# A change to a kernel

A Trainium2 kernel in raw Bass. Each change is traced through the code before it is run; then its result is given, and at the end why.

## The inputs

From the reference program:

~~~python
kernel_name = 'mk_dlrm_tower_d1_rec_r8_2a03e6'
~~~

The reference program's inputs, by name, type and shape:

~~~text
r_dense_features: float32 [2048, 128]
ids: int32 [2048, 26]
tbl_0: float32 [1000, 128]
tbl_1: float32 [1000, 128]
tbl_2: float32 [125000, 128]
tbl_3: float32 [1000, 128]
tbl_4: float32 [12500, 128]
tbl_5: float32 [1250, 128]
tbl_6: float32 [1000, 128]
tbl_7: float32 [12500, 128]
tbl_8: float32 [1000, 128]
tbl_9: float32 [1000, 128]
tbl_10: float32 [1250, 128]
tbl_11: float32 [1250, 128]
tbl_12: float32 [1000, 128]
tbl_13: float32 [1000, 128]
tbl_14: float32 [1250, 128]
tbl_15: float32 [1000, 128]
tbl_16: float32 [1250, 128]
tbl_17: float32 [1000, 128]
tbl_18: float32 [1000, 128]
tbl_19: float32 [1250, 128]
tbl_20: float32 [1250, 128]
tbl_21: float32 [12500, 128]
tbl_22: float32 [1250, 128]
tbl_23: float32 [1000, 128]
tbl_24: float32 [12500, 128]
tbl_25: float32 [1000, 128]
W_top1: float32 [479, 512]
b_top1: float32 [512]
W_top2: float32 [512, 256]
b_top2: float32 [256]
W_top3: float32 [256, 1]
~~~

## The kernel

This version passes the check below.

~~~python
import concourse.bass as bass
from concourse import mybir
from contextlib import ExitStack
NUM_HOT = 8
def dlrm_tower(nc, ids, dense, tables, ident, hot_ids, hot_tables, hot_rows, pick, w1, b1, w2, b2, w3, out):
    fp32 = mybir.dt.float32
    fp32r = mybir.dt.float32r
    fp16 = mybir.dt.float16
    i32 = mybir.dt.int32
    ALU = mybir.AluOpType
    ACT = mybir.ActivationFunctionType
    P = 128
    TURNS = ids.shape[0] // 2
    NC = len(tables)
    NH = len(hot_tables)
    NR = NC + 1
    NF = NR + NH
    D = dense.shape[2]
    NJ = NF - 1
    HALF_K = 16
    SB = 2 * P
    HP_ROWS, HC = hot_rows.shape
    SLOTS = 4
    N1, N2 = w1.shape[1], w2.shape[1]
    C1, C2 = N1 // P, N2 // P
    PIECES, FILL = pair_pieces(NF)
    ZC = len(FILL)
    GROUPS = (NR + 3) // 4
    GATHERED = 16 * NC
    MOVED = 16 * len(PIECES)
    RELUS = C1 + C2
    assert NH == 8 and SLOTS == 4 and GROUPS == 5 and C1 == 4 and C2 == 2 and NR + NH == 27
    FRONTS = [("hot", 0), ("hot", 1), ("rows", 0, 0), ("hot", 2), ("rows", 0, 1), ("hot", 3), ("rows", 0, 2),
              ("hot", 4), ("rows", 0, 3), ("hot", 5), ("rows", 0, 4), ("hot", 6), ("hot", 7)]
    TILE1 = [("rows", 1, g) for g in range(GROUPS)]
    FRONT = (len(FRONTS) + GROUPS) // 2
    STEPS = (FRONTS + TILE1[:2] + [("gram", 0, 0)] + TILE1[2:4] + [("gram", 0, 1)] + TILE1[4:]
             + [("layer", "1a"), ("layer", "1b"), ("dense",), ("gram", 1, 0), ("layer", "2"),
                ("gram", 1, 1), ("layer", "3")])
    LAST_STEPS = (FRONTS + [("gram", 0, 0), ("gram", 0, 1)] + TILE1
                  + [("gram", 1, 0), ("gram", 1, 1), ("layer", "1a"), ("layer", "1b"), ("dense",),
                     ("layer", "2"), ("layer", "3")])
    ctx = ExitStack()
    with ctx:
        def sb(name, shape, dt=fp32):
            return ctx.enter_context(nc.sbuf_tensor(name, shape, dt))
        def sem(name):
            return ctx.enter_context(nc.semaphore(name))
        idx = [sb(f"idx{t}", [P, NC], i32) for t in range(2)]
        rows = [sb(f"rows{t}", [P, NR, D]) for t in range(2)]
        feats = sb("feats", [D, 2, P, NF])
        dense_hi = sb("dense_hi", [D, 4, 2, 32], fp32r)
        dense_lo = sb("dense_lo", [D, 4, 2, 32], fp32r)
        gram = sb("gram", [P, NJ * SB])
        pairs = sb("pairs", [P, ZC, SB])
        pairs_hi = sb("pairs_hi", [P, ZC, SB], fp32r)
        pairs_lo = sb("pairs_lo", [P, ZC, SB], fp32r)
        h1 = sb("h1", [P, C1, SB])
        h2 = h1[:, 0:C2, :]
        ident_sb = sb("ident_sb", [P, P])
        w1_hi = sb("w1_hi", [P, ZC + 1, N1], fp32r)
        w1_lo = sb("w1_lo", [P, ZC + 1, N1], fp32r)
        w2_sb = sb("w2_sb", [P, C1, N2])
        w3_sb = sb("w3_sb", [P, C2])
        b1_sb = sb("b1_sb", [P, C1])
        b2_sb = sb("b2_sb", [P, C2])
        hot_hi = sb("hot_hi", [P, NH, HC, D], fp32r)
        hot_lo = sb("hot_lo", [P, NH, HC, D], fp32r)
        onehot = [sb(f"onehot{n}", [P, HC, SB], fp32r) for n in range(SLOTS)]
        hot_rows_sb = sb("hot_rows_sb", [P, HC])
        hot_ids_sb = sb("hot_ids_sb", [NH, TURNS * SB], fp16)
        pick_sb = sb("pick_sb", [NH, NH], fp16)
        y = gram[64:65, 0:TURNS * SB]
        raw = [gram[0:HP_ROWS, n * HC * D:(n + 1) * HC * D] for n in range(SLOTS)]
        raw_w1 = h1[:, :, :].rearrange("p c n -> p (c n)")
        raw_ids = gram[0:NH, SLOTS * HC * D:SLOTS * HC * D + TURNS * SB].bitcast(i32)
        psum = ctx.enter_context(nc.psum_tensor("psum", [P, 8, 512], fp32))
        FP, GP, HP, IP = (0, 1), (2, 3), (4, 5), (6, 7)
        idx_in = [sem(f"idx_in{t}") for t in range(2)]
        dense_in = [sem(f"dense_in{t}") for t in range(2)]
        gathered = [sem(f"gathered{t}") for t in range(2)]
        raw_in = [sem(f"raw_in{n}") for n in range(SLOTS)]
        ids_in = sem("ids_in")
        consts_in = sem("consts_in")
        weights_in = sem("weights_in")
        raw_w1_in = sem("raw_w1_in")
        w1_rounded = sem("w1_rounded")
        w1_split = sem("w1_split")
        pairs_rounded = sem("pairs_rounded")
        pairs_split = sem("pairs_split")
        dense_rounded = sem("dense_rounded")
        hot_rounded = sem("hot_rounded")
        hot_split = sem("hot_split")
        ids_cast = sem("ids_cast")
        spread = sem("spread")
        compared = sem("compared")
        front = [sem(f"front{b}") for b in range(2)]
        front_out = [sem(f"front_out{b}") for b in range(2)]
        gram_done = [sem(f"gram_done{h}") for h in range(2)]
        gram_out = [sem(f"gram_out{h}") for h in range(2)]
        pairs_in = sem("pairs_in")
        mlp_a = sem("mlp_a")
        mlp_b = sem("mlp_b")
        relu_out = sem("relu_out")
        dense_out = sem("dense_out")
        y_out = sem("y_out")
        stored = sem("stored")
        tile_begun = sem("tile_begun")
        block = ctx.enter_context(nc.Block())
        def front_use(*use):
            n = (FRONTS + TILE1).index(use)
            return n % 2, n // 2 + 1
        def wait_front(eng, sems, s, *use):
            b, n = front_use(*use)
            eng.wait_ge(sems[b], FRONT * s + n)
        def wait_transposed(eng, s, t):
            wait_front(eng, front, s, "rows", t, GROUPS - 1)
        def copy_gram(eng, copy, h, s, t, first):
            dst = gram[0:NJ, :].rearrange("i (j s t h k) -> i j s t h k", j=NJ, s=4, t=2, h=2)
            if t == 0 and not first:
                eng.wait_ge(pairs_in, MOVED * s)
            eng.wait_ge(gram_done[h], 2 * s + t + 1)
            for q in range(4):
                copy(dst[:, :, q, t, h, :],
                     psum[32 * q:32 * q + NJ, GP[h], 0:HALF_K * NJ].rearrange(
                         "i (k j) -> i j k", j=NJ)).then_inc(gram_out[h], 1)
        W1_HALVES = ((0, 2), (2, 4))
        @block.sync
        def _(sp):
            def load_ids(s):
                for t in range(2):
                    sp.wait_ge(gathered[t], GATHERED * s)
                    sp.dma_start(idx[t][:, :], ids[2 * s + t, :, :]).then_inc(idx_in[t], 16)
            def load_dense(s):
                for t in range(2):
                    wait_transposed(sp, s - 1, t)
                    sp.dma_start(rows[t][:, 0, :], dense[2 * s + t, :, :]).then_inc(dense_in[t], 16)
            def move_pairs(s):
                for h in range(2):
                    sp.wait_ge(gram_out[h], 8 * (s + 1))
                for c, p0, n, j0, w in PIECES:
                    sp.dma_start(pairs[p0:p0 + n * w, c, :],
                                 gram[0:n, (j0 - 1) * SB:(j0 - 1 + w) * SB].rearrange(
                                     "i (j b) -> i j b", j=w)).then_inc(pairs_in, 16)
            def load_w1(half):
                a, b = W1_HALVES[half]
                sp.dma_start(raw_w1.rearrange("p (c n) -> p c n", n=N1),
                             w1.rearrange("(c p) n -> p c n", p=P)[:, a:b, :]).then_inc(raw_w1_in, 16)
            for t in range(2):
                sp.dma_start(idx[t][:, :], ids[t, :, :]).then_inc(idx_in[t], 16)
            sp.dma_start(raw_ids, hot_ids).then_inc(ids_in, 16)
            sp.dma_start(pick_sb[:, :], pick).then_inc(consts_in, 16)
            sp.dma_start(hot_rows_sb[0:HP_ROWS, :], hot_rows).then_inc(consts_in, 16)
            sp.dma_start(ident_sb[:, :], ident).then_inc(consts_in, 16)
            for f in range(NH):
                if f >= SLOTS:
                    sp.wait_ge(hot_split, f - SLOTS + 1)
                sp.dma_start(raw[f % SLOTS], hot_tables[f].rearrange("(p c) d -> p (c d)", c=HC)
                             ).then_inc(raw_in[f % SLOTS], 16)
                if f == SLOTS - 1:
                    for t in range(2):
                        sp.dma_start(rows[t][:, 0, :], dense[t, :, :]).then_inc(dense_in[t], 16)
                    load_w1(0)
                    sp.dma_start(w2_sb[:, :, :], w2.rearrange("(c p) n -> p c n", p=P)).then_inc(weights_in, 16)
                    sp.dma_start(w3_sb[:, :], w3).then_inc(weights_in, 16)
                    sp.dma_start(b1_sb[:, :], b1).then_inc(weights_in, 16)
                    sp.dma_start(b2_sb[:, :], b2).then_inc(weights_in, 16)
            load_ids(1)
            sp.wait_ge(w1_split, 1)
            load_w1(1)
            load_dense(1)
            move_pairs(0)
            with sp.Fori(2, TURNS) as s:
                load_ids(s)
                load_dense(s)
                move_pairs(s - 1)
            move_pairs(TURNS - 1)
            sp.wait_ge(y_out, TURNS)
            sp.dma_start(out, y).then_inc(stored, 16)
            sp.wait_ge(stored, 16)
        @block.gpsimd
        def _(pool):
            def turn(s, first):
                for t in range(2):
                    pool.wait_ge(idx_in[t], 16 * (s + 1))
                    if not first:
                        wait_transposed(pool, s - 1, t)
                    pool.sem_inc(tile_begun, 1)
                    for f in range(NC):
                        pool.indirect_dma_start(
                            out=rows[t][:, f + 1, :], out_offset=None, in_=tables[f],
                            in_offset=bass.IndirectOffsetOnAxis(ap=idx[t][:, f:f + 1], axis=0),
                        ).then_inc(gathered[t], 16)
            turn(0, True)
            with pool.Fori(1, TURNS) as s:
                turn(s, False)
        @block.vector
        def _(dve):
            def compare(s, f, first):
                dve.wait_ge(spread, NH * s + f - f % 2 + 2)
                if f >= SLOTS:
                    wait_front(dve, front, s, "hot", f - SLOTS)
                elif not first:
                    wait_front(dve, front, s - 1, "hot", f + NH - SLOTS)
                ids_b = psum[0:HP_ROWS, IP[f // 2 % 2], (f % 2) * SB:(f % 2 + 1) * SB]
                nc.vector.tensor_tensor(
                    onehot[f % SLOTS][0:HP_ROWS, :, :],
                    ids_b.rearrange("p (o b) -> p o b", o=1).to_broadcast([HP_ROWS, HC, SB]),
                    hot_rows_sb[0:HP_ROWS, :].rearrange("p (c o) -> p c o", o=1).to_broadcast(
                        [HP_ROWS, HC, SB]),
                    ALU.is_equal).then_inc(compared, 1)
            def copy(o, x):
                return nc.vector.tensor_copy(o, x)
            def rest(f):
                dve.wait_ge(hot_rounded, f + 1)
                nc.vector.tensor_tensor(hot_lo[0:HP_ROWS, f, :, :].rearrange("p c d -> p (c d)"), raw[f % SLOTS],
                                        hot_hi[0:HP_ROWS, f, :, :].rearrange("p c d -> p (c d)").bitcast(fp32),
                                        ALU.subtract).then_inc(hot_split, 1)
            def rest_of_w1(half):
                a, b = W1_HALVES[half]
                dve.wait_ge(w1_rounded, half + 1)
                nc.vector.tensor_tensor(w1_lo[:, a:b, :].rearrange("p c n -> p (c n)"), raw_w1,
                                        w1_hi[:, a:b, :].rearrange("p c n -> p (c n)").bitcast(fp32),
                                        ALU.subtract).then_inc(w1_split, 1)
            def rest_of_pairs(s):
                for c in range(ZC):
                    dve.wait_ge(pairs_rounded, ZC * s + c + 1)
                    nc.vector.tensor_tensor(pairs_lo[0:FILL[c], c, :], pairs[0:FILL[c], c, :],
                                            pairs_hi[0:FILL[c], c, :].bitcast(fp32),
                                            ALU.subtract).then_inc(pairs_split, 1)
            def rest_of_dense(s):
                dve.wait_ge(dense_rounded, s + 1)
                nc.vector.tensor_tensor(dense_lo[:, :, :, :].rearrange("d s t k -> d t s k"),
                                        feats[:, :, :, 0].rearrange("d t (s k) -> d t s k", s=4),
                                        dense_hi[:, :, :, :].bitcast(fp32).rearrange("d s t k -> d t s k"),
                                        ALU.subtract).then_inc(dense_out, 1)
            def turn(s, first, last):
                for f in range(SLOTS, NH):
                    if first:
                        rest(f)
                    compare(s, f, first)
                if first:
                    rest_of_w1(0)
                else:
                    rest_of_pairs(s - 1)
                if last:
                    copy_gram(dve, copy, 1, s, 0, first)
                    copy_gram(dve, copy, 1, s, 1, first)
                    rest_of_dense(s)
                    return
                for f in (0, 1):
                    compare(s + 1, f, False)
                copy_gram(dve, copy, 1, s, 0, first)
                for f in (2, 3):
                    compare(s + 1, f, False)
                if first:
                    rest_of_w1(1)
                rest_of_dense(s)
                copy_gram(dve, copy, 1, s, 1, first)
            dve.wait_ge(ids_in, 16)
            nc.vector.tensor_copy(hot_ids_sb[:, :], raw_ids).then_inc(ids_cast, 1)
            dve.wait_ge(consts_in, 16 * 3)
            for f in range(SLOTS):
                rest(f)
                compare(0, f, True)
            turn(0, True, False)
            with dve.Fori(1, TURNS - 1) as s:
                turn(s, False, False)
            turn(TURNS - 1, False, True)
            rest_of_pairs(TURNS - 1)
        @block.scalar
        def _(act):
            def copy(o, x):
                return nc.scalar.activation(o, x, ACT.Copy)
            def round_hot(f):
                act.wait_ge(raw_in[f % SLOTS], 16 * (f // SLOTS + 1))
                copy(hot_hi[0:HP_ROWS, f, :, :].rearrange("p c d -> p (c d)"), raw[f % SLOTS]).then_inc(hot_rounded, 1)
            def round_w1(half):
                a, b = W1_HALVES[half]
                act.wait_ge(raw_w1_in, 16 * (half + 1))
                copy(w1_hi[:, a:b, :].rearrange("p c n -> p (c n)"), raw_w1).then_inc(w1_rounded, 1)
            def round_pairs(s):
                act.wait_ge(pairs_in, MOVED * (s + 1))
                for c in range(ZC):
                    copy(pairs_hi[0:FILL[c], c, :], pairs[0:FILL[c], c, :]).then_inc(pairs_rounded, 1)
            def copy_hot(s, f):
                b, n = front_use("hot", f)
                act.wait_ge(front[b], FRONT * s + n)
                copy(feats[:, :, :, NR + f].rearrange("d t n -> d (t n)"),
                     psum[:, FP[b], 0:SB]).then_inc(front_out[b], 1)
            def copy_rows(s, t, g, first):
                w = min(4, NR - 4 * g)
                b, n = front_use("rows", t, g)
                act.wait_ge(front[b], FRONT * s + n)
                if g == 0 and not first:
                    act.wait_ge(dense_out, s)
                copy(feats[:, t, :, 4 * g:4 * g + w],
                     psum[:, FP[b], 0:w * P].rearrange("d (f n) -> d n f", f=w)).then_inc(front_out[b], 1)
            def round_dense(s):
                for t in range(2):
                    wait_front(act, front_out, s, "rows", t, 0)
                copy(dense_hi[:, :, :, :].rearrange("d s t k -> d t s k"),
                     feats[:, :, :, 0].rearrange("d t (s k) -> d t s k", s=4)).then_inc(dense_rounded, 1)
            def relu(dst, bias, bank, chunks):
                for n, c in enumerate(chunks):
                    nc.scalar.activation(dst[:, c, :], psum[:, bank, n * SB:(n + 1) * SB], ACT.Relu,
                                         bias=bias[:, c:c + 1]).then_inc(relu_out, 1)
            def layer1a(s):
                act.wait_ge(mlp_a, 2 * s + 1)
                relu(h1, b1_sb, HP[0], (0, 1))
            def layer1b(s):
                act.wait_ge(mlp_b, 2 * s + 1)
                relu(h1, b1_sb, HP[1], (2, 3))
            def layer2(s):
                act.wait_ge(mlp_a, 2 * s + 2)
                relu(h2, b2_sb, HP[0], (0, 1))
            def layer3(s):
                act.wait_ge(mlp_b, 2 * s + 2)
                copy(y[:, bass.ds(s * SB, SB)], psum[0:1, HP[1], 0:SB]).then_inc(y_out, 1)
            layers = {"1a": layer1a, "1b": layer1b, "2": layer2, "3": layer3}
            def turn(s, steps, first):
                for kind, *n in steps:
                    if kind == "hot":
                        if first and n[0] >= SLOTS - 1 and n[0] < NH - 1:
                            round_hot(n[0] + 1)
                        copy_hot(s, *n)
                        if first and n[0] == NH - 1:
                            round_w1(0)
                        if n[0] == NH - 1 and not first:
                            round_pairs(s - 1)
                    elif kind == "rows":
                        copy_rows(s, *n, first)
                    elif kind == "gram" and n[1] == 0:
                        copy_gram(act, copy, 0, s, n[0], first)
                        if first and n[0] == 0:
                            round_w1(1)
                    elif kind == "dense":
                        round_dense(s)
                    elif kind == "layer" and not first:
                        layers[n[0]](s - 1)
            for f in range(SLOTS):
                round_hot(f)
            act.wait_ge(weights_in, 16 * 4)
            turn(0, STEPS, True)
            with act.Fori(1, TURNS - 1) as s:
                turn(s, STEPS, False)
            turn(TURNS - 1, LAST_STEPS, False)
            round_pairs(TURNS - 1)
            for layer in layers.values():
                layer(TURNS - 1)
        @block.tensor
        def _(pe):
            def spread_ids(s, f):
                nc.tensor.matmul(psum[0:HP_ROWS, IP[f // 2 % 2], (f % 2) * SB:(f % 2 + 1) * SB],
                                 pick_sb[:, f:f + 1].to_broadcast([NH, HP_ROWS]), hot_ids_sb[:, bass.ds(s * SB, SB)],
                                 start=True, stop=True).then_inc(spread, 1)
            def hot(s, f, first, last_turn):
                pe.wait_ge(compared, NH * s + f + 1)
                if first:
                    pe.wait_ge(hot_split, f + 1)
                b, n = front_use("hot", f)
                if not (first and n == 1):
                    pe.wait_ge(front_out[b], FRONT * s + n - 1)
                for part in (hot_hi, hot_lo):
                    for c in range(HC):
                        last = nc.tensor.matmul(psum[:, FP[b], 0:SB], part[0:HP_ROWS, f, c, :],
                                                onehot[f % SLOTS][0:HP_ROWS, c, :],
                                                start=(part is hot_hi and c == 0),
                                                stop=(part is hot_lo and c == HC - 1))
                last.then_inc(front[b], 1)
                if f % 2 == 1:
                    for n in (f + 3, f + 4):
                        if n < NH:
                            spread_ids(s, n)
                        elif not last_turn:
                            spread_ids(s + 1, n - NH)
            def transposes(s, t, g):
                if g == 0:
                    pe.wait_ge(dense_in[t], 16 * (s + 1))
                    pe.wait_ge(gathered[t], GATHERED * (s + 1))
                b, n = front_use("rows", t, g)
                pe.wait_ge(front_out[b], FRONT * s + n - 1)
                for f in range(4 * g, min(4 * g + 4, NR)):
                    last = nc.tensor.transpose(psum[:, FP[b], (f - 4 * g) * P:(f - 4 * g + 1) * P],
                                               rows[t][:, f, :], ident_sb[:, :])
                last.then_inc(front[b], 1)
            def grams(s, t, h, first):
                if h == 0:
                    wait_front(pe, front_out, s, "rows", t, GROUPS - 1)
                    wait_front(pe, front_out, s, *(("hot", NH - 1) if t == 0 else ("rows", 1, GROUPS - 2)))
                if not (first and t == 0):
                    pe.wait_ge(gram_out[h], 4 * (2 * s + t))
                for k in range(HALF_K):
                    for q in range(4):
                        n = 32 * q + HALF_K * h + k
                        last = nc.tensor.matmul(psum[32 * q:32 * q + NJ, GP[h], k * NJ:(k + 1) * NJ],
                                                feats[:, t, n, 0:NJ], feats[:, t, n, 1:NF],
                                                start=True, stop=True)
                last.then_inc(gram_done[h], 1)
            def layer1(half, done):
                for c in (2 * half, 2 * half + 1):
                    o = psum[:, HP[half], (c % 2) * SB:(c % 2 + 1) * SB]
                    x = [tuple(x[:, :, :, :].rearrange("d s t k -> d (s t k)") for x in (dense_hi, dense_lo))]
                    x += [(pairs_hi[0:FILL[z], z, :], pairs_lo[0:FILL[z], z, :]) for z in range(ZC)]
                    for n, (x_hi, x_lo) in enumerate(x):
                        z = (n - 1) % (ZC + 1)
                        rows_in = D if n == 0 else FILL[z]
                        w_hi, w_lo = (w[0:rows_in, z, c * P:(c + 1) * P] for w in (w1_hi, w1_lo))
                        nc.tensor.matmul(o, w_hi, x_hi, start=(n == 0), stop=False)
                        nc.tensor.matmul(o, w_hi, x_lo, start=False, stop=False)
                        last = nc.tensor.matmul(o, w_lo, x_hi, start=False, stop=(n == ZC))
                last.then_inc(done, 1)
            def layer1a(s):
                pe.wait_ge(pairs_split, ZC * (s + 1))
                pe.wait_ge(dense_out, s + 1)
                pe.wait_ge(w1_split, 2)
                if not (isinstance(s, int) and s == 0):
                    pe.wait_ge(relu_out, RELUS * s)
                layer1(0, mlp_a)
            def layer1b(s):
                if not (isinstance(s, int) and s == 0):
                    pe.wait_ge(y_out, s)
                layer1(1, mlp_b)
            def layer2(s):
                pe.wait_ge(relu_out, RELUS * s + C1)
                for m in range(C2):
                    for c in range(C1):
                        last = nc.tensor.matmul(psum[:, HP[0], m * SB:(m + 1) * SB],
                                                w2_sb[:, c, m * P:(m + 1) * P], h1[:, c, :],
                                                start=(c == 0), stop=(c == C1 - 1))
                last.then_inc(mlp_a, 1)
            def layer3(s):
                pe.wait_ge(relu_out, RELUS * (s + 1))
                for m in range(C2):
                    last = nc.tensor.matmul(psum[0:1, HP[1], 0:SB], w3_sb[:, m:m + 1], h2[:, m, :],
                                            start=(m == 0), stop=(m == C2 - 1))
                last.then_inc(mlp_b, 1)
            layers = {"1a": layer1a, "1b": layer1b, "2": layer2, "3": layer3}
            def turn(s, steps, first, last_turn):
                for kind, *n in steps:
                    if kind == "hot":
                        hot(s, *n, first, last_turn)
                    elif kind == "rows":
                        transposes(s, *n)
                    elif kind == "gram":
                        grams(s, *n, first)
                    elif kind == "layer" and not first:
                        layers[n[0]](s - 1)
            pe.wait_ge(consts_in, 16 * 3)
            pe.wait_ge(ids_cast, 1)
            for f in range(4):
                spread_ids(0, f)
            turn(0, STEPS, True, False)
            pe.wait_ge(weights_in, 16 * 4)
            with pe.Fori(1, TURNS - 1) as s:
                turn(s, STEPS, False, False)
            turn(TURNS - 1, LAST_STEPS, False, True)
            layer1a(TURNS - 1)
            layer1b(TURNS - 1)
            layer2(TURNS - 1)
            layer3(TURNS - 1)
def pair_pieces(nf):
    blocks, top = [], nf - 1
    while top > 0:
        w = min(3, top)
        blocks.append((top, top - w + 1, w))
        top -= w
    size = [n * w for n, _, w in blocks]
    def place(fill, at):
        if at == len(blocks):
            return []
        for c in range(len(fill)):
            if fill[c] + size[at] <= 128:
                rest = place(fill[:c] + [fill[c] + size[at]] + fill[c + 1:], at + 1)
                if rest is not None:
                    return [c] + rest
        return None
    chunks = -(-sum(size) // 128)
    while (placed := place([0] * chunks, 0)) is None:
        chunks += 1
    fill, pieces = [0] * chunks, []
    for c, (n, j0, w) in zip(placed, blocks):
        pieces.append((c, fill[c], n, j0, w))
        fill[c] += n * w
    return pieces, fill
def kernel(**inputs):
    import numpy as np
    import concourse.bacc as bacc
    from concourse.bass_utils import run_bass_kernel_spmd
    ids = np.asarray(inputs["ids"])
    dense = np.asarray(inputs["r_dense_features"])
    w1 = np.asarray(inputs["W_top1"])
    tables = [np.asarray(inputs[f"tbl_{f}"]) for f in range(ids.shape[1])]
    batch, d = dense.shape
    nf = len(tables) + 1
    hot = [f for f, x in enumerate(tables) if x.shape[0] == 1000][:NUM_HOT]
    cold = [f for f in range(len(tables)) if f not in hot]
    order = [0] + [f + 1 for f in cold + hot]
    def by_tile(a):
        return a.reshape(batch // 256, 4, 2, 32, -1).transpose(0, 2, 1, 3, 4).reshape(batch // 128, 128, -1)
    pieces, fill = pair_pieces(nf)
    rows = np.full((len(fill) + 1, 128), -1)
    row_of = {(i, j): n for n, (i, j) in enumerate(zip(*np.triu_indices(nf, 1)))}
    for c, p0, n, j0, w in pieces:
        for i in range(n):
            for j in range(j0, j0 + w):
                if i < j:
                    rows[c, p0 + w * i + j - j0] = row_of[tuple(sorted((order[i], order[j])))]
    rows[-1, :d] = len(row_of) + np.arange(d)
    padded = np.concatenate([w1, np.zeros((1, w1.shape[1]), w1.dtype)])
    by_tiles = by_tile(ids)
    arrays = {
        "ids": by_tiles[:, :, cold],
        "dense": by_tile(dense),
        "ident": np.eye(128, dtype=np.float32),
        "hot_ids": by_tiles[:, :, hot].transpose(2, 0, 1).reshape(len(hot), batch),
        "hot_rows": np.arange(1000, dtype=np.float32).reshape(125, 8),
        "pick": np.eye(len(hot), dtype=np.float16),
        "w1": padded[rows.ravel()],
        "b1": np.asarray(inputs["b_top1"]).reshape(-1, 128).T,
        "w2": np.asarray(inputs["W_top2"]),
        "b2": np.asarray(inputs["b_top2"]).reshape(-1, 128).T,
        "w3": np.asarray(inputs["W_top3"]).reshape(-1, 128).T,
    }
    for f, x in enumerate(tables):
        arrays[f"table{f}"] = x
    arrays = {k: np.ascontiguousarray(v) for k, v in arrays.items()}
    nc = bacc.Bacc("TRN2", target_bir_lowering=False, num_devices=1)
    ap = {k: nc.dram_tensor(k, v.shape, mybir.dt.from_np(v.dtype), kind="ExternalInput").ap()
          for k, v in arrays.items()}
    out = nc.dram_tensor("out", (1, batch), mybir.dt.float32, kind="ExternalOutput").ap()
    dlrm_tower(nc, ap["ids"], ap["dense"], [ap[f"table{f}"] for f in cold], ap["ident"], ap["hot_ids"],
               [ap[f"table{f}"] for f in hot], ap["hot_rows"], ap["pick"],
               ap["w1"], ap["b1"], ap["w2"], ap["b2"], ap["w3"], out)
    r = run_bass_kernel_spmd(nc, [arrays], core_ids=[0])
    return r.results[0]["out"].reshape(batch, 1)
~~~

## The check

Each version is built for the chip and then run in the instruction-level simulator with its race detector on. The run must end, and the outputs must be finite and agree with the reference within bounds. A version can fail by a data race, a semaphore race, a deadlock, NaN or inf, wrong values, a read of memory that it has not written, or a refusal by the build. The simulator fills memory that was never written with NaN and refuses most reads of bytes that still belong to an earlier tile. The race detector takes semaphore waits and drains, with what follows from them, as order. Queue order serves between TensorE's matmuls and transposes, except in the row-tile case below; on another engine it does not order a compute instruction's write after an earlier compute instruction's read, whatever the distance. It also counts as data races, when nothing orders them, two engines on one PSUM bank and 32-partition quadrant, reads included; two matmuls from different row tiles of one tiling mode into one bank and quadrant; and two Pool instructions in which different Q7 cores both read or both write the same 16 partitions, the cores being counted from each operand's start partition. A wait on an engine's compute instruction covers its earlier compute instructions. Most reads of SBUF or PSUM bytes last written under another tensor's name are refused, padding included.

## Change 1, to the kernel above

~~~diff
--- before.py
+++ after.py
@@ -318,7 +318,7 @@
                 act.wait_ge(mlp_b, 2 * s + 2)
                 copy(y[:, bass.ds(s * SB, SB)], psum[0:1, HP[1], 0:SB]).then_inc(y_out, 1)
             layers = {"1a": layer1a, "1b": layer1b, "2": layer2, "3": layer3}
-            def turn(s, steps, first):
+            def turn(s, steps, first, last):
                 for kind, *n in steps:
                     if kind == "hot":
                         if first and n[0] >= SLOTS - 1 and n[0] < NH - 1:
@@ -337,15 +337,16 @@
                     elif kind == "dense":
                         round_dense(s)
                     elif kind == "layer" and not first:
+                        if last and n[0] == "3":
+                            round_pairs(s)
                         layers[n[0]](s - 1)
             for f in range(SLOTS):
                 round_hot(f)
             act.wait_ge(weights_in, 16 * 4)
-            turn(0, STEPS, True)
+            turn(0, STEPS, True, False)
             with act.Fori(1, TURNS - 1) as s:
-                turn(s, STEPS, False)
-            turn(TURNS - 1, LAST_STEPS, False)
-            round_pairs(TURNS - 1)
+                turn(s, STEPS, False, False)
+            turn(TURNS - 1, LAST_STEPS, False, True)
             for layer in layers.values():
                 layer(TURNS - 1)
         @block.tensor
@@ -422,9 +423,11 @@
                     pe.wait_ge(y_out, s)
                 layer1(1, mlp_b)
             def layer2(s):
-                pe.wait_ge(relu_out, RELUS * s + C1)
+                pe.wait_ge(relu_out, RELUS * s + 2)
                 for m in range(C2):
                     for c in range(C1):
+                        if m == 0 and c > 1:
+                            pe.wait_ge(relu_out, RELUS * s + c + 1)
                         last = nc.tensor.matmul(psum[:, HP[0], m * SB:(m + 1) * SB],
                                                 w2_sb[:, c, m * P:(m + 1) * P], h1[:, c, :],
                                                 start=(c == 0), stop=(c == C1 - 1))
~~~

### Trace

1. The diff, in order.
 - ScalarE `turn` gains `last`; all three calls are touched.
 - In the ScalarE layer branch, `if last and n[0] == "3": round_pairs(s)` now precedes `layers["3"](s - 1)`. It touches `pairs`, `pairs_hi`, `pairs_in` and `pairs_rounded`.
 - The standalone `round_pairs(TURNS - 1)` after the last turn goes.
 - TensorE `layer2`: the opening wait drops from `RELUS * s + C1` (+4) to +2. Waits at `RELUS * s + c + 1` are added for m=0, c=2 and c=3. It touches `relu_out`, `h1` and bank `HP[0]`=4.

2. Calls and names. The calls become `turn(0, STEPS, True, False)`, `turn(s, STEPS, False, False)` and `turn(TURNS - 1, LAST_STEPS, False, True)`, all with four arguments. `LAST_STEPS` holds `("layer", "3")` once, so `round_pairs(TURNS-1)` is issued once, with an integer s. `pairs_rounded` still totals ZC per turn. No new operand or buffer appears.

3. Could the earlier `round_pairs` wait for ever? Let T = TURNS. It waits `pairs_in >= MOVED * T`, so `move_pairs(T-1)` must run, which needs both `gram_out[h] >= 8T`.
 - Half 0 is copied by ScalarE at `("gram",0,0)` and `("gram",1,0)`. In `LAST_STEPS` both come before every layer step, so they are already issued.
 - Half 1 is copied by VectorE in its last turn: four `compare`s, `rest_of_pairs(T-2)`, then the two copies. `rest_of_pairs(T-2)` needs `pairs_rounded` from `round_pairs(T-2)`, issued at hot 7 of the same ScalarE turn, earlier.
 - TensorE issues `grams(T-1,1,1)` before `layer1a(T-2)` in `LAST_STEPS`.
 None of these needs `y_out` of turn T-2, which is what ScalarE now produces after the wait. TensorE `layer3(T-2)` needs `relu_out >= 6(T-1)`, and those relus are issued before `round_pairs`. No cycle exists.

4. Does `pairs_hi` get overwritten while TensorE still reads turn T-2's values? The readers are `layer1a(T-2)` and `layer1b(T-2)`. ScalarE's order is now 1a, 1b, dense, 2, `round_pairs(T-1)`, 3. Its `layer1b` has `act.wait_ge(mlp_b, 2 * s + 1)`, the increment on the last `layer1b` matmul. The Trainium skill's TensorE page states that matmuls complete in program order, so this covers all of layer 1's reads. The lost position behind `layer3`'s wait was not needed for this.

5. The other user of `pairs_hi` is VectorE's `rest_of_pairs(T-2)`. It increments `pairs_split`; TensorE's `layer1a(T-2)` waits `pairs_split >= ZC*(T-1)` before raising `mlp_a`, and ScalarE has waited on `mlp_a`. The write is behind those reads. `pairs_lo` is written by `rest_of_pairs(T-1)` only after `dve.wait_ge(pairs_rounded, ...)`, which follows ScalarE's wait on `mlp_b`; ordered as well.

6. What may now overlap that could not before? Formerly `pairs_split = ZC*T` implied that `layer3(T-2)` was finished on ScalarE. Now TensorE can start `layer1a(T-1)` while ScalarE performs `layer3(T-2)`.
 - `layer1a(T-1)` writes bank 4; `layer3` reads `HP[1]`, bank 5. The last ScalarE readers of bank 4 are the layer-2 relus, covered by `pe.wait_ge(relu_out, RELUS * s)` = 6(T-1).
 - `layer1b(T-1)` writes bank 5, behind `pe.wait_ge(y_out, s)` with s = T-1, which is `layer3(T-2)`'s increment.
 - ScalarE's later `layer1a(T-1)` rewrites `h1` chunks 0 and 1, aliased as `h2`. TensorE's `layer3(T-2)` reads them, and ScalarE's `layer3` waited `mlp_b >= 2(T-2)+2` first.
 Nothing is uncovered there.

7. `y` lies in `gram` row 64; `move_pairs(T-1)` reads only rows 0 to 25 at most, and copies write rows 0 to 25. Writing `y` for T-2 after the pairs wait meets no byte of them.

8. Is the earlier start of `layer2` safe? RELUS=6. For s=0, the waits are 2, then 3 before c=2 and 4 before c=3. For s=1: 8, 9, 10. For s=T-1: 6T-4, 6T-3, 6T-2. The relu increments per turn are chunk 0 (+1), 1 (+2), 2 (+3), 3 (+4), then two of layer 2 (+5, +6). Each matmul at c reads `h1[:, c, :]` after the count c+1 at least, and m=1 comes after +4. All increments are by ScalarE alone, a strict FIFO per the Trainium skill's PSUM page, so each count names one relu.

9. Does `layer2` collide on PSUM while `layer1b`'s relus run? `layer2` writes bank 4. Its previous content was read by the 1a relus, counts +1 and +2, both finished at the opening wait. The relus for chunks 2 and 3 read bank 5 (`HP[1]`). Two different banks: the Trainium skill's PSUM page places collisions within one bank and quadrant, so this overlap is allowed.

10. Can the split waits upset accumulation? With m=0, c=0 starts and c=3 stops; only waits come between, with no matmul into bank 4. The m=1 start clears the bank's bits after m=0 has finished, as the columns are disjoint and never accumulated again. Values are unchanged.

11. Can `layer2` deadlock or race with `h2` writes? ScalarE's `layer2` writes chunks 0 and 1 after `mlp_a >= 2s+2`, raised by the last matmul of TensorE `layer2`, behind all its reads of `h1`. The 1b relus need `mlp_b = 2s+1`, raised by TensorE `layer1b`, issued before `layer2` in every step list and in the tail. The +3 and +4 waits are therefore met.

12. Weighing: no fault found. The riskiest new access is the earlier write of `pairs_hi` in the last turn, closed by `act.wait_ge(mlp_b, 2 * s + 1)` in `layer1b(T-2)`; next is the bank 4 write by `layer2`, closed by `pe.wait_ge(relu_out, RELUS * s + 2)`. The forecast is that the version ends cleanly with unchanged values.

Verdict before the run: it passes the check (chance of passing: 95 in 100).

### Result

The version passed the check.

## Why change 1 passed

A near version failed with a data race:

~~~text
PsumBankConflict: PSUM bank conflict (core 0): PE WRITE(psum) and the earlier Activation READ(psum) both use PSUM bank 4, partitions 0-31, and nothing orders them: the earlier instruction is Activation instruction #64 and engine PE is only synchronized with Activation instructions through #63.
Prior Instruction I-780 : ACT Activation out=[dt.float32@h1_set+256:[[1024, 128], [1, 256]]] in=[dt.float32@psum_set+2304:[[4096, 128], [1, 256]], dt.float32@b1_sb_set+1:[[4, 128], [1, 1]], 1, 0] func=ActivationFunctionType.Relu  update:S[relu_out]++1
[cut]
~~~

From that version to this one:

~~~diff
--- before.py
+++ after.py
@@ -424,7 +424,8 @@
                 layer1(1, mlp_b)
             def layer2(s):
+                pe.wait_ge(relu_out, RELUS * s + 2)
                 for m in range(C2):
                     for c in range(C1):
-                        if m == 0:
+                        if m == 0 and c > 1:
                             pe.wait_ge(relu_out, RELUS * s + c + 1)
                         last = nc.tensor.matmul(psum[:, HP[0], m * SB:(m + 1) * SB],
~~~

The easiest place to break is TensorE's `layer2`, which now starts before all of layer 1's relus are done. Its matmuls write `psum[:, HP[0], ...]`, bank 4, and ScalarE's `layer1a` relus for chunks 0 and 1 read that same bank. The line that keeps it right is `pe.wait_ge(relu_out, RELUS * s + 2)`: both bank 4 reads are finished before the first matmul writes. The waits for c=2 and c=3 then guard only `h1` chunks whose relus read bank 5.

The near version lacked that line and waited `RELUS * s + c + 1` from c=0, so the first matmul ran at count +1. Its message shows this: the prior instruction I-780 is an Activation reading `psum_set+2304`, which is bank 4 (4 × 512 = 2048) plus 256, writing `h1_set+256` with bias `b1_sb_set+1`, so the chunk 1 relu. PE was synchronized only through the instruction before it. The deciding rule, one bank and 32-partition quadrant for one engine at a time, comes from the check and the PSUM skill page, which reports the collision on hardware too.

The moved `round_pairs` holds because ScalarE has already waited on `mlp_b` at `2 * s + 1` in `layer1b`.

The trace in hindsight. Step 9 decided it: it placed the chunk 0 and 1 relus in bank 4, "both finished at the opening wait", and the chunk 2 and 3 relus in bank 5, which is the distinction the near version's message turns on. Steps 3 to 6 close the moved `round_pairs`; the result agrees that no deadlock or race follows on that path. The counts recompute: 2, 3, 4 at s=0; 8, 9, 10 at s=1; 6T-4, 6T-3, 6T-2 at the last turn. Step 12 ranked the `pairs_hi` write above the bank 4 write, though the near version broke at the latter.

To carry over. When a single wait before a group of matmuls is split into per-operand waits, check separately that the first wait still covers every other engine's read of the PSUM bank being written, not only the operand about to be read.
